# A change to a kernel

A Trainium2 kernel in raw Bass. Each change is traced through the code before it is run; then its result is given, and at the end why.

## The inputs

From the reference program:

~~~python
kernel_name = 'mk_lm_tower_d1_tok_ids1024_r4_4e2a29'
~~~

The reference program's inputs, by name, type and shape:

~~~text
x: int32 [4, 512]
L0_tok_weight: float32 [256, 50257]
L0_tok_bias: float32 [256]
L0_attn_x_r: float32 [1, 1, 256]
L0_attn_x_w: float32 [1, 1, 256]
L0_attn_x_k: float32 [1, 1, 256]
L0_attn_x_v: float32 [1, 1, 256]
L0_attn_x_a: float32 [1, 1, 256]
L0_attn_x_g: float32 [1, 1, 256]
L0_attn_w0: float32 [1, 1, 256]
L0_attn_w1: float32 [256, 64]
L0_attn_w2: float32 [64, 256]
L0_attn_a0: float32 [1, 1, 256]
L0_attn_a1: float32 [256, 64]
L0_attn_a2: float32 [64, 256]
L0_attn_v0: float32 [1, 1, 256]
L0_attn_v1: float32 [256, 32]
L0_attn_v2: float32 [32, 256]
L0_attn_g1: float32 [256, 128]
L0_attn_g2: float32 [128, 256]
L0_attn_k_k: float32 [1, 1, 256]
L0_attn_k_a: float32 [1, 1, 256]
L0_attn_r_k: float32 [4, 64]
L0_attn_Wr: float32 [256, 256]
L0_attn_Wk: float32 [256, 256]
L0_attn_Wv: float32 [256, 256]
L0_attn_Wo: float32 [256, 256]
L0_attn_ln_w: float32 [256]
L0_attn_ln_b: float32 [256]
L0_ffn_w_red: float32 [256, 16]
L0_ffn_wg: float32 [8, 16]
L0_ffn_W1: float32 [8, 256, 512]
L0_ffn_b1: float32 [8, 512]
L0_ffn_W2: float32 [8, 512, 256]
L0_ffn_b2: float32 [8, 256]
~~~

## The kernel

This version passes the check below. Parts that the changes do not touch are left out, as marked.

~~~python
from contextlib import ExitStack
import concourse.bass as bass
from concourse import mybir
F32 = mybir.dt.float32
U32 = mybir.dt.uint32
ALU = mybir.AluOpType
ACT = mybir.ActivationFunctionType
AX = mybir.AxisListType
B, T, C = 4, 512, 256
H, HS = 4, 64
L = 32
TILES = T // L
CH = 4
SLABS = TILES // CH
BLK = CH * B
NT = BLK * L
UN = 2 * CH * 2
E, HID, G = 8, 512, 16
HC = HID // 128
DECAY = -0.6065306597126334
LN_EPS, GN_EPS = 1e-5, 0.00064
VECS = ["x_r", "x_w", "x_k", "x_v", "x_a", "x_g", "w0", "a0", "v0", "k_k", "k_a", "r_k", "ln_w", "ln_b"]
CONSTS = [("ident", 128), ("ones_bd", 128), ("mean_bd", 128), ("strict_bd", 128), ("upto", L), ("pairs", L),
          ("eye", L), ("low", 4 * L), ("half", 2), ("iota", E)]
def build(nc, table, tokens, tok_bias, cvec, consts, W, w1, w2, a1, a2, v1, v2, g1, g2, w_red, wg, W1, b1, W2, b2, out):
    ctx = ExitStack()
    with ctx:
        def sem(name):
            return ctx.enter_context(nc.semaphore(name))
        at = [0]
        WORDS = 52000
        arena = ctx.enter_context(nc.sbuf_tensor("arena", [128, WORDS], F32))
        def carve(*dims):
            n = 1
            for d in dims:
                n *= d
            flat = arena[:, at[0]:at[0] + n]
            at[0] += n
            assert at[0] <= WORDS, at[0]
            if len(dims) == 1:
                return flat
            names = "abcdef"[:len(dims)]
            return flat.rearrange(f"p ({' '.join(names)}) -> p {' '.join(names)}",
                                  **{k: d for k, d in zip(names[:-1], dims[:-1])})
        res = carve(TILES, C)
        cst = {}
# ... lines 47 to 54 left out
        eps_ln = carve(1)
        eps_gn = carve(1)
        ids = carve(TILES).bitcast(U32)
        ident = cst["ident"]
        shared = at[0]
        bias_rows = carve(C)
        w_sb = {k: carve(2, C) for k in "rkvo"}
        w1_sb, a1_sb, v1_sb, g1_sb = carve(2, 64), carve(2, 64), carve(2, 32), carve(2, 128)
        w2_sb, a2_sb, v2_sb, g2_sb = carve(C), carve(C), carve(C), carve(C)
        xT = carve(2, CH + 1, B * L)
        def over(start, *dims):
            keep = at[0]
            at[0] = start
            buf = carve(*dims)
            at[0] = keep
            return buf
# ... lines 71 to 109 left out
        xn2 = carve(TILES, C)
        xT2 = carve(2, TILES * 128)
        red = carve(TILES * 128)
        logits, ex, onehot, picked = carve(TILES, E), carve(TILES, E), carve(TILES, E), carve(TILES, E)
        top, topf = carve(TILES, E), carve(TILES, E)
        topi = carve(TILES, E).bitcast(U32)
        esum, score = carve(TILES), carve(TILES)
        pickedT = carve(TILES * 128)
        wred_sb = carve(2, G)
        wg_sb, wgn, wgsq, wgT = carve(G), carve(G), carve(G), carve(E)
        wgs = carve(2)
        b1_sb = carve(E, HC)
        b2_sb = carve(C)
        W1_sb = [carve(2, HID) for _ in range(2)]
        W2_sb = [carve(HC, C) for _ in range(2)]
        hT = [carve(HC, NT) for _ in range(2)]
        ps = ctx.enter_context(nc.psum_tensor("ps", [128, 8, 512], F32))
        names = """consts_in weights_in ids_in rows_in ffn_in wexp_in0 wexp_in1 biased stats1_ok mom1_ok sd1_ok zeroed rstd1_ok
        xn_ok xT_ps xT_carry xT_ok xx_ok mix_ok  k_ps r_ps v_ps lv_ps lw_ps vg_ps la_ps w_ps lg_ps a_ps g_ps
        k_ok r_ok v_ok lv_ok lw_ok vg_ok la_ok w_ok lg_ok a_ok g_ok
        kk_ok sq_ok nrm_ps nrm_ok nmax_ok ninv_ok kkn_ok scan_ok prod_ok invp_ok t1_ok k2_ok rkr_ok rt_ps rtv_ok
        vd_ok vs_ok v2_ok vbd_ok ar_ok abd_ok bn_ok bbd_ok kbd_ok m_ps tok_ps tok_ok vcmp_ok
        masks_ok u0_ok x_ps x_ok t_ps t_ok u_ok ubd_ok
        w_ps_c w_ok_c sa_ps sa_ok sabd_ok s_ps y_ps s_sum s_ok sbd_ok yT_ok mean_ps yd_ok ysq_ok var_ps ysd_ok
        yinv_ok yz1 yz2 yz3 z_ok o_ps slab_ok
        stats2_ok mom2_ok sd2_ok rstd2_ok xn2_ok xT2_ps xT2_ok red_ps red_ok wgsq_ok wgsum_ok wgsd_ok wgmax_ok wginv_ok wgn_ok
        wgT_ps wgT_ok lg2_ps lg2_ok topv_ok topi_ok topf_ok onehot_ok dif_ok exp_ok esum_ok score_ok picked_ok
        pT_ps pT_ok b2_ps b2_ok h_ps h_ok o2_ps o2_ok  out_done""".split()
        s = {n: sem(n) for n in names}
        block = ctx.enter_context(nc.Block())
        def unit(p, c, b):
            return (p * CH + c) * 2 + b // 2
        @block.sync
        def _(sp):
            at_c = 0
            for name, width in CONSTS:
                sp.dma_start(cst[name], consts[:, at_c:at_c + width]).then_inc(s["consts_in"], 16)
                at_c += width
            sp.dma_start(cv, cvec[:, :]).then_inc(s["consts_in"], 16)
            sp.dma_start(bias_rows, tok_bias[:, :]).then_inc(s["consts_in"], 16)
            for n, key in enumerate("rkvo"):
                sp.dma_start(w_sb[key], W[n]).then_inc(s["weights_in"], 16)
            for dst, src in ((w1_sb, w1), (a1_sb, a1), (v1_sb, v1), (g1_sb, g1)):
                sp.dma_start(dst, src[:, :, :]).then_inc(s["weights_in"], 16)
            for dst, src, rows in ((w2_sb, w2, 64), (a2_sb, a2, 64), (v2_sb, v2, 32), (g2_sb, g2, 128)):
                sp.dma_start(dst[0:rows, :], src[:, :]).then_inc(s["weights_in"], 16)
            sp.wait_ge(s["slab_ok"], SLABS + 1)
            sp.dma_start(wred_sb, w_red[:, :, :]).then_inc(s["ffn_in"], 16)
            sp.dma_start(wg_sb[0:E, :], wg[:, :]).then_inc(s["ffn_in"], 16)
            sp.dma_start(b1_sb, b1[:, :, :]).then_inc(s["ffn_in"], 16)
            sp.dma_start(b2_sb[0:E, :], b2[:, :]).then_inc(s["ffn_in"], 16)
            for e in range(E):
                if e >= 2:
                    sp.wait_ge(s["o2_ps"], (e - 1) * TILES)
                sp.dma_start(W1_sb[e % 2], W1[e]).then_inc(s[f"wexp_in{e % 2}"], 16)
                sp.dma_start(W2_sb[e % 2], W2[e]).then_inc(s[f"wexp_in{e % 2}"], 16)
            for t in range(TILES):
                sp.wait_ge(s["o2_ok"], (E - 1) * TILES + t + 1)
                sp.dma_start(out[t], res[:, t, :]).then_inc(s["out_done"], 16)
            sp.wait_ge(s["out_done"], 16 * TILES)
        @block.gpsimd
        def _(pool):
            pool.dma_start(ids, tokens[:, :]).then_inc(s["ids_in"], 16)
            pool.wait_ge(s["ids_in"], 16)
            for t in range(TILES):
                pool.indirect_dma_start(out=res[:, t, :], out_offset=None, in_=table[:, :],
                                        in_offset=bass.IndirectOffsetOnAxis(ap=ids[:, t:t + 1], axis=0)
                                        ).then_inc(s["rows_in"], 16)
            with pool.Fori(0, SLABS) as i:
                n = i + 1
                pool.wait_ge(s["v_ok"], n)
                pool.wait_ge(s["slab_ok"], n)
                nc.gpsimd.tensor_tensor(v2nd, v, v, ALU.subtract).then_inc(s["vd_ok"], 1)
                pool.wait_ge(s["vd_ok"], n)
                pool.wait_ge(s["vg_ok"], n)
                nc.gpsimd.tensor_tensor(v2nd, v2nd, vgate, ALU.mult).then_inc(s["vs_ok"], 1)
                pool.wait_ge(s["vs_ok"], n)
                nc.gpsimd.tensor_tensor(v2nd, v2nd, v, ALU.add).then_inc(s["v2_ok"], 1)
        @block.scalar
        def _(act):
            act.wait_ge(s["mom1_ok"], 1)
            nc.scalar.activation(stdev, moments[:, :, 1], ACT.Sqrt, bias=eps_ln).then_inc(s["sd1_ok"], 1)
            act.wait_ge(s["zeroed"], 1)
            act.wait_ge(s["consts_in"], 16 * (len(CONSTS) + 2))
            with act.Fori(0, SLABS) as i:
                n = i + 1
                act.wait_ge(s["xT_ps"], n)
                nc.scalar.copy(xT[:, :, 0, :], xT[:, :, CH, :]).then_inc(s["xT_carry"], 1)
                act.wait_ge(s["xT_carry"], n)
                nc.scalar.copy(xT[:, :, 1:CH + 1, :], ps[:, 0:2, :].rearrange("p a (c t) -> p a c t", c=CH)).then_inc(s["xT_ok"], 1)
# ... lines 200 to 209 left out
                def sigmoid2(dst, bank, bias, ready, done):
                    act.wait_ge(s[ready], n)
                    nc.scalar.activation(dst[:, 0, :], ps[:, bank, :], ACT.Sigmoid, bias=vec[bias][:, 0:1])
                    nc.scalar.activation(dst[:, 1, :], ps[:, bank + 1, :], ACT.Sigmoid, bias=vec[bias][:, 1:2]).then_inc(s[done], 1)
# ... lines 214 to 272 left out
            act.wait_ge(s["wgsum_ok"], 1)
            nc.scalar.activation(wgs[0:E, 1:2], wgs[0:E, 0:1], ACT.Sqrt).then_inc(s["wgsd_ok"], 1)
            for t in range(0, TILES, CH):
                act.wait_ge(s["xT2_ps"], t // CH + 1)
                nc.scalar.copy(xT2[:, :, t * 128:(t + CH) * 128], ps[:, 0:2, :]).then_inc(s["xT2_ok"], 1)
            for t in range(SLABS):
                act.wait_ge(s["red_ps"], t + 1)
                nc.scalar.copy(red[0:G, t * NT:(t + 1) * NT], ps[0:G, 2 + t % 2, :]).then_inc(s["red_ok"], 1)
            act.wait_ge(s["dif_ok"], 1)
            nc.scalar.activation(ex, ex, ACT.Exp).then_inc(s["exp_ok"], 1)
            for e in range(E):
                for sl in range(SLABS):
                    g = e * SLABS + sl
                    if g >= 2:
                        act.wait_ge(s["o2_ps"], CH * (g - 1))
                    for m in range(HC):
                        act.wait_ge(s["h_ps"], g * HC + m + 1)
                        nc.scalar.activation(hT[g % 2][:, m, :], ps[:, m % 4, :], ACT.Gelu,
                                             bias=b1_sb[:, e, m:m + 1]).then_inc(s["h_ok"], 1)
        @block.vector
        def _(dve):
            V = nc.vector
            V.memset(eps_ln, LN_EPS)
            V.memset(eps_gn, GN_EPS).then_inc(s["slab_ok"], 1)
            V.memset(scan_keep, 1.0)
            V.memset(state, 0.0)
# ... lines 299 to 301 left out
            for buf in (a_bd, b_bd, k_bd, v_bd, u_bd):
                last = V.memset(buf, 0.0)
            last.then_inc(s["zeroed"], 1)
            dve.wait_ge(s["zeroed"], 1)
            V.memset(scan_keep.rearrange("p (b t) -> p b t", t=L)[:, :, 0:1], 0.0).then_inc(s["zeroed"], 1)
# ... lines 307 to 310 left out
                V.tensor_tensor(res[:, t, :], res[:, t, :], bias_rows, ALU.add).then_inc(s["biased"], 1)
# ... lines 312 to 321 left out
            with dve.Fori(0, SLABS) as i:
# ... lines 323 to 395 left out
                def per_unit(mask):
                    return mask.unsqueeze(1).broadcast_to([128, UN, L])
# ... lines 398 to 405 left out
                V.tensor_tensor(u_c, u_c, per_unit(cst["eye"]), ALU.add).then_inc(s["u_ok"], 1)
# ... lines 407 to 444 left out
                dve.wait_ge(s["yz2"], n)
                V.tensor_tensor(yd, yd, rtv, ALU.add).then_inc(s["yz3"], 1)
                dve.wait_ge(s["yz3"], n)
                V.tensor_tensor(tmp, yd, gate, ALU.mult).then_inc(s["z_ok"], 1)
                dve.wait_ge(s["o_ps"], n)
                rows = res[:, bass.ds(i * CH, CH), :].rearrange("p t c -> p (t c)")
                V.tensor_tensor(rows, ps[:, 4:6, :].rearrange("p a x -> p (a x)"), rows, ALU.add).then_inc(s["slab_ok"], 1)
            dve.wait_ge(s["slab_ok"], SLABS + 1)
            for t in range(TILES):
                V.bn_stats(stats[:, t, :], res[:, t, :]).then_inc(s["stats2_ok"], 1)
            for t in range(TILES):
                dve.wait_ge(s["stats2_ok"], t + 1)
                last = V.bn_aggr(moments[:, t, :], stats[:, t, :])
            last.then_inc(s["mom2_ok"], 1)
            dve.wait_ge(s["ffn_in"], 64)
            V.tensor_tensor(wgsq[0:E, :], wg_sb[0:E, :], wg_sb[0:E, :], ALU.mult).then_inc(s["wgsq_ok"], 1)
            dve.wait_ge(s["wgsq_ok"], 1)
            V.reduce_sum(wgs[0:E, 0:1], wgsq[0:E, :], axis=AX.X).then_inc(s["wgsum_ok"], 1)
            dve.wait_ge(s["sd2_ok"], 1)
            V.reciprocal(rstd, stdev).then_inc(s["rstd2_ok"], 1)
            dve.wait_ge(s["rstd2_ok"], 1)
            for t in range(TILES):
                V.tensor_scalar(xn2[:, t, :], res[:, t, :], moments[:, t, 0:1], rstd[:, t:t + 1],
                                ALU.subtract, ALU.mult).then_inc(s["xn2_ok"], 1)
            dve.wait_ge(s["wgsd_ok"], 1)
            V.tensor_scalar(wgs[0:E, 1:2], wgs[0:E, 1:2], 1e-4, None, ALU.max).then_inc(s["wgmax_ok"], 1)
            dve.wait_ge(s["wgmax_ok"], 1)
            V.reciprocal(wgs[0:E, 0:1], wgs[0:E, 1:2]).then_inc(s["wginv_ok"], 1)
            dve.wait_ge(s["wginv_ok"], 1)
            V.tensor_scalar(wgn[0:E, :], wg_sb[0:E, :], wgs[0:E, 0:1], None, ALU.mult).then_inc(s["wgn_ok"], 1)
            dve.wait_ge(s["wgT_ps"], 1)
            V.tensor_copy(wgT[0:G, :], ps[0:G, 4, 0:E]).then_inc(s["wgT_ok"], 1)
            dve.wait_ge(s["lg2_ps"], 1)
            V.tensor_copy(logits, ps[:, 5, 0:TILES * E].rearrange("p (t e) -> p t e", e=E)).then_inc(s["lg2_ok"], 1)
            dve.wait_ge(s["lg2_ok"], 1)
            for t in range(TILES):
                V.max(top[:, t, :], logits[:, t, :]).then_inc(s["topv_ok"], 1)
            for t in range(TILES):
                dve.wait_ge(s["topv_ok"], t + 1)
                last = V.max_index(topi[:, t, :], top[:, t, :], logits[:, t, :])
            last.then_inc(s["topi_ok"], 1)
            V.tensor_tensor(ex, logits, top[:, :, 0:1].broadcast_to([128, TILES, E]), ALU.subtract).then_inc(s["dif_ok"], 1)
            dve.wait_ge(s["topi_ok"], 1)
            V.tensor_copy(topf[:, :, 0:1], topi[:, :, 0:1]).then_inc(s["topf_ok"], 1)
            dve.wait_ge(s["topf_ok"], 1)
            V.tensor_tensor(onehot, cst["iota"].unsqueeze(1).broadcast_to([128, TILES, E]),
                            topf[:, :, 0:1].broadcast_to([128, TILES, E]), ALU.is_equal).then_inc(s["onehot_ok"], 1)
            dve.wait_ge(s["exp_ok"], 1)
            V.reduce_sum(esum, ex, axis=AX.X).then_inc(s["esum_ok"], 1)
            dve.wait_ge(s["esum_ok"], 1)
            V.reciprocal(score, esum).then_inc(s["score_ok"], 1)
            dve.wait_ge(s["score_ok"], 1)
            dve.wait_ge(s["onehot_ok"], 1)
            V.tensor_tensor(picked, onehot, score.unsqueeze(2).broadcast_to([128, TILES, E]), ALU.mult).then_inc(s["picked_ok"], 1)
            dve.wait_ge(s["picked_ok"], 1)
            for t in range(0, TILES, CH):
                dve.wait_ge(s["pT_ps"], t // CH + 1)
                V.tensor_copy(pickedT[0:E, t * 128:(t + CH) * 128], ps[0:E, 6, :]).then_inc(s["pT_ok"], 1)
            for t in range(TILES):
                dve.wait_ge(s["b2_ps"], t + 1)
                V.tensor_tensor(res[:, t, :], ps[:, 4 + t % 2, 0:C], res[:, t, :], ALU.add).then_inc(s["b2_ok"], 1)
            for e in range(E):
                for t in range(TILES):
                    g = e * TILES + t
                    dve.wait_ge(s["o2_ps"], g + 1)
                    if e == 0:
                        dve.wait_ge(s["b2_ok"], t + 1)
                    else:
                        dve.wait_ge(s["o2_ok"], g - TILES + 1)
                    V.scalar_tensor_tensor(out=res[:, t, :], in0=ps[:, 4 + g % 4, 0:C], scalar=picked[:, t, e:e + 1],
                                           in1=res[:, t, :], op0=ALU.mult, op1=ALU.add).then_inc(s["o2_ok"], 1)
        @block.tensor
        def _(pe):
            mm = nc.tensor.matmul
            pe.wait_ge(s["consts_in"], 16 * (len(CONSTS) + 2))
            pe.wait_ge(s["weights_in"], 16 * 12)
            pe.wait_ge(s["zeroed"], 1)
            with pe.Fori(0, SLABS) as i:
                n = i + 1
# ... lines 524 to 528 left out
                def full(w, src, bank):
                    for m in range(2):
                        for kt in range(2):
                            last = mm(ps[:, bank + m, :], w[:, kt, m * 128:(m + 1) * 128], src[:, kt, :], start=kt == 0, stop=kt == 1)
                    return last
                def down(w, src, bank, rows):
                    for kt in range(2):
                        last = mm(ps[0:rows, bank, :], w[:, kt, :], src[:, kt, :], start=kt == 0, stop=kt == 1)
                    return last
                def up(w, src, bank, rows):
                    for m in range(2):
                        last = mm(ps[:, bank + m, :], w[0:rows, m * 128:(m + 1) * 128], src[0:rows, :], start=True, stop=True)
                    return last
# ... lines 542 to 668 left out
                last.then_inc(s["o_ps"], 1)
            pe.wait_ge(s["slab_ok"], SLABS + 1)
            for t in range(0, TILES, CH):
                pe.wait_ge(s["xn2_ok"], t + CH)
                if t:
                    pe.wait_ge(s["xT2_ok"], t // CH)
                for p in range(2):
                    for c in range(CH):
                        last = nc.tensor.transpose(ps[:, p, c * 128:(c + 1) * 128], xn2[:, t + c, p * 128:(p + 1) * 128], ident)
                last.then_inc(s["xT2_ps"], 1)
            pe.wait_ge(s["ffn_in"], 64)
            for t in range(SLABS):
                pe.wait_ge(s["xT2_ok"], t + 1)
                if t >= 2:
                    pe.wait_ge(s["red_ok"], t - 1)
                for p in range(2):
                    last = mm(ps[0:G, 2 + t % 2, :], wred_sb[:, p, :], xT2[:, p, t * NT:(t + 1) * NT], start=p == 0, stop=p == 1)
                last.then_inc(s["red_ps"], 1)
            pe.wait_ge(s["wgn_ok"], 1)
            nc.tensor.transpose(ps[0:G, 4, 0:E], wgn[0:E, :], ident[0:E, 0:E]).then_inc(s["wgT_ps"], 1)
            pe.wait_ge(s["wgT_ok"], 1)
            pe.wait_ge(s["red_ok"], SLABS)
            for t in range(TILES):
                last = mm(ps[:, 5, t * E:(t + 1) * E], red[0:G, t * 128:(t + 1) * 128], wgT[0:G, :], start=True, stop=True)
            last.then_inc(s["lg2_ps"], 1)
            pe.wait_ge(s["picked_ok"], 1)
            for t in range(0, TILES, CH):
                if t:
                    pe.wait_ge(s["pT_ok"], t // CH)
                for c in range(CH):
                    last = nc.tensor.transpose(ps[0:E, 6, c * 128:(c + 1) * 128], picked[:, t + c, :], ident)
                last.then_inc(s["pT_ps"], 1)
            for t in range(TILES):
                pe.wait_ge(s["pT_ok"], t // CH + 1)
                if t >= 2:
                    pe.wait_ge(s["b2_ok"], t - 1)
                mm(ps[:, 4 + t % 2, 0:C], pickedT[0:E, t * 128:(t + 1) * 128], b2_sb[0:E, :], start=True, stop=True).then_inc(s["b2_ps"], 1)
            pe.wait_ge(s["b2_ok"], TILES)
            GROUPS = E * SLABS
            def hidden(g):
                e, sl = g // SLABS, g % SLABS
                if sl == 0:
                    pe.wait_ge(s[f"wexp_in{e % 2}"], 32 * (e // 2 + 1))
                for m in range(HC):
                    if g:
                        pe.wait_ge(s["h_ok"], (g - 1) * HC + m + 1)
                    for kt in range(2):
                        last = mm(ps[:, m, :], W1_sb[e % 2][:, kt, m * 128:(m + 1) * 128], xT2[:, kt, sl * NT:(sl + 1) * NT],
                                  start=kt == 0, stop=kt == 1)
                    last.then_inc(s["h_ps"], 1)
            def project(g):
                e, sl = g // SLABS, g % SLABS
                pe.wait_ge(s["h_ok"], (g + 1) * HC)
                for c in range(CH):
                    t = g * CH + c
                    if t >= 4:
                        pe.wait_ge(s["o2_ok"], t - 3)
                    for m in range(HC):
                        last = mm(ps[:, 4 + t % 4, 0:C], hT[g % 2][:, m, c * 128:(c + 1) * 128], W2_sb[e % 2][:, m, :],
                                  start=m == 0, stop=m == HC - 1)
                    last.then_inc(s["o2_ps"], 1)
            hidden(0)
            for g in range(1, GROUPS):
                hidden(g)
                project(g - 1)
            project(GROUPS - 1)
def kernel(**inputs):
    import numpy as np
    import concourse.bacc as bacc
    from concourse.bass_utils import run_bass_kernel_spmd
    a = {name: np.asarray(value) for name, value in inputs.items()}
    P = "L0_attn_"
    def two(w):
        return np.ascontiguousarray(w.reshape(2, 128, -1).transpose(1, 0, 2))
    row = np.arange(128)
    t = row % L
    col = np.arange(L)
    f = np.float32
    bd64 = (row[:, None] // 64 == row[None, :] // 64).astype(f)
    strict = (t[:, None] < col[None, :]).astype(f)
    low = [((t[:, None] // w == col[None, :] // w) & (t[:, None] % w >= w // 2) & (col[None, :] % w < w // 2)).astype(f)
           for w in (4, 8, 16, 32)]
    made = {
        "ident": np.eye(128, dtype=f), "ones_bd": bd64, "mean_bd": bd64 / f(HS),
        "strict_bd": ((row[:, None] // L == row[None, :] // L) & (t[:, None] < row[None, :] % L)).astype(f),
        "upto": (t[:, None] <= col[None, :]).astype(f),
        "pairs": strict * (t[:, None] // 2 == col[None, :] // 2).astype(f),
        "eye": (t[:, None] == col[None, :]).astype(f),
        "low": np.concatenate(low, axis=1),
        "half": (row[:, None] // L % 2 == np.arange(2)[None, :]).astype(f),
        "iota": np.broadcast_to(np.arange(E, dtype=f), (128, E)),
    }
    arrays = {
        "table": np.ascontiguousarray(a["L0_tok_weight"].T),
        "tokens": np.ascontiguousarray(a["x"].reshape(B, TILES, L).transpose(0, 2, 1).reshape(128, TILES)).view(np.uint32),
        "tok_bias": np.ascontiguousarray(np.broadcast_to(a["L0_tok_bias"], (128, C))),
        "cvec": np.ascontiguousarray(np.concatenate([a[P + v].reshape(2, 128).T for v in VECS], axis=1)),
        "consts": np.ascontiguousarray(np.concatenate([made[name] for name, _ in CONSTS], axis=1)),
        "W": np.stack([two(a[P + "W" + c]) for c in "rkvo"]),
        "w1": two(a[P + "w1"]), "w2": a[P + "w2"], "a1": two(a[P + "a1"]), "a2": a[P + "a2"],
        "v1": two(a[P + "v1"]), "v2": a[P + "v2"], "g1": two(a[P + "g1"]), "g2": a[P + "g2"],
        "w_red": two(a["L0_ffn_w_red"]), "wg": a["L0_ffn_wg"],
        "W1": np.ascontiguousarray(a["L0_ffn_W1"].reshape(E, 2, 128, HID).transpose(0, 2, 1, 3)),
        "b1": np.ascontiguousarray(a["L0_ffn_b1"].reshape(E, HC, 128).transpose(2, 0, 1)),
        "W2": np.ascontiguousarray(a["L0_ffn_W2"].reshape(E, HC, 128, C).transpose(0, 2, 1, 3)),
        "b2": a["L0_ffn_b2"],
    }
    arrays = {name: np.ascontiguousarray(value) for name, value in arrays.items()}
    nc = bacc.Bacc("TRN2", target_bir_lowering=False, num_devices=1)
    args = [nc.dram_tensor(name, value.shape, mybir.dt.from_np(value.dtype), kind="ExternalInput").ap()
            for name, value in arrays.items()]
    args.append(nc.dram_tensor("out", (TILES, 128, C), F32, kind="ExternalOutput").ap())
    build(nc, *args)
    got = run_bass_kernel_spmd(nc, [arrays], core_ids=[0]).results[0]["out"]
    return np.ascontiguousarray(np.asarray(got).reshape(TILES, B, L, C).transpose(1, 0, 2, 3).reshape(B, T, C))
~~~

## The check

Each version is built for the chip and then run in the instruction-level simulator with its race detector on. The run must end, and the outputs must be finite and agree with the reference within bounds. A version can fail by a data race, a semaphore race, a deadlock, NaN or inf, wrong values, a read of memory that it has not written, or a refusal by the build. The simulator fills memory that was never written with NaN and refuses most reads of bytes that still belong to an earlier tile.

## Change 1, to the kernel above

~~~diff
--- before.py
+++ after.py
@@ -17,12 +17,17 @@
 UN = 2 * CH * 2
 E, HID, G = 8, 512, 16
 HC = HID // 128
+ROUTE = """wgsq wgmax wginv lg2 topi topf count scan_t more start tiles end base passed start2 place place2 place3 owner owner2 esum""".split()
+SORTED = TILES + E
 DECAY = -0.6065306597126334
 LN_EPS, GN_EPS = 1e-5, 0.00064
 VECS = ["x_r", "x_w", "x_k", "x_v", "x_a", "x_g", "w0", "a0", "v0", "k_k", "k_a", "r_k", "ln_w", "ln_b"]
 CONSTS = [("ident", 128), ("ones_bd", 128), ("mean_bd", 128), ("strict_bd", 128), ("upto", L), ("pairs", L),
-          ("eye", L), ("low", 4 * L), ("half", 2), ("iota", E)]
-def build(nc, table, tokens, tok_bias, cvec, consts, W, w1, w2, a1, a2, v1, v2, g1, g2, w_red, wg, W1, b1, W2, b2, out):
+          ("eye", L), ("low", 4 * L), ("half", 2), ("iota", E),
+          ("before", 128), ("tile_rows", TILES), ("tile_no", SORTED)]
+def after(step):
+    return ROUTE.index(step) + 1
+def build(nc, table, tokens, tok_bias, cvec, consts, W, w1, w2, a1, a2, v1, v2, g1, g2, w_red, wg, W1, b1, W2, b2, sorted_x, sorted_o, out):
     ctx = ExitStack()
     with ctx:
         def sem(name):
@@ -55,6 +60,7 @@
         eps_ln = carve(1)
         eps_gn = carve(1)
         ids = carve(TILES).bitcast(U32)
+        zero_row = carve(C)
         ident = cst["ident"]
         shared = at[0]
         bias_rows = carve(C)
@@ -118,13 +124,27 @@
         wred_sb = carve(2, G)
         wg_sb, wgn, wgsq, wgT = carve(G), carve(G), carve(G), carve(E)
         wgs = carve(2)
-        b1_sb = carve(E, HC)
         b2_sb = carve(C)
-        W1_sb = [carve(2, HID) for _ in range(2)]
-        W2_sb = [carve(HC, C) for _ in range(2)]
-        hT = [carve(HC, NT) for _ in range(2)]
+        W1_sb = carve(E * 2 * HID)
+        W2_sb = carve(E * HC * C)
+        b1_sb = carve(E * HID)
+        ones_sb = carve(128)
+        keep_e = carve(E * TILES)
+        count, upto_t, start_t = carve(E, TILES), carve(E, TILES), carve(E, TILES)
+        more, tiles_e, end_e, base_e = carve(E, TILES), carve(E), carve(E), carve(E)
+        place_e, place_f = carve(TILES, E), carve(TILES)
+        place = carve(TILES).bitcast(U32)
+        passed, owner_f = carve(SORTED, E), carve(SORTED)
+        owner = carve(SORTED).bitcast(U32)
+        x_s = [carve(C) for _ in range(2)]
+        x_sT = [carve(2, 128) for _ in range(2)]
+        h_pre = [carve(HID) for _ in range(2)]
+        h_act = [carve(HID) for _ in range(2)]
+        hT = [carve(HC, 128) for _ in range(2)]
+        o_s = [carve(C) for _ in range(2)]
+        back = carve(TILES, C)
         ps = ctx.enter_context(nc.psum_tensor("ps", [128, 8, 512], F32))
-        names = """consts_in weights_in ids_in rows_in ffn_in wexp_in0 wexp_in1 biased stats1_ok mom1_ok sd1_ok zeroed rstd1_ok
+        names = """route consts_in weights_in ids_in rows_in ffn_in wexp_in0 wexp_in1 biased stats1_ok mom1_ok sd1_ok zeroed rstd1_ok
         xn_ok xT_ps xT_carry xT_ok xx_ok mix_ok  k_ps r_ps v_ps lv_ps lw_ps vg_ps la_ps w_ps lg_ps a_ps g_ps
         k_ok r_ok v_ok lv_ok lw_ok vg_ok la_ok w_ok lg_ok a_ok g_ok
         kk_ok sq_ok nrm_ps nrm_ok nmax_ok ninv_ok kkn_ok scan_ok prod_ok invp_ok t1_ok k2_ok rkr_ok rt_ps rtv_ok
@@ -132,9 +152,11 @@
         masks_ok u0_ok x_ps x_ok t_ps t_ok u_ok ubd_ok
         w_ps_c w_ok_c sa_ps sa_ok sabd_ok s_ps y_ps s_sum s_ok sbd_ok yT_ok mean_ps yd_ok ysq_ok var_ps ysd_ok
         yinv_ok yz1 yz2 yz3 z_ok o_ps slab_ok
-        stats2_ok mom2_ok sd2_ok rstd2_ok xn2_ok xT2_ps xT2_ok red_ps red_ok wgsq_ok wgsum_ok wgsd_ok wgmax_ok wginv_ok wgn_ok
-        wgT_ps wgT_ok lg2_ps lg2_ok topv_ok topi_ok topf_ok onehot_ok dif_ok exp_ok esum_ok score_ok picked_ok
-        pT_ps pT_ok b2_ps b2_ok h_ps h_ok o2_ps o2_ok  out_done""".split()
+        stats2_ok mom2_ok sd2_ok rstd2_ok xn2_ok xT2_ps xT2_ok red_ps red_ok  wgsum_ok wgsd_ok   wgn_ok
+        wgT_ps wgT_ok lg2_ps  topv_ok   onehot_ok dif_ok exp_ok  score_ok picked_ok
+        pT_ps pT_ok b2_ps b2_ok zero_ok cleared ffn_set wexp_in tot_ps
+                place_u    owner_u
+        scattered xs_in0 xs_in1 xsT_ps xsT_ok h_ps pre_ok act_ok hT_ps hT_ok o2_ps o2_ok o_out0 o_out1 back_in final_ok out_done""".split()
         s = {n: sem(n) for n in names}
         block = ctx.enter_context(nc.Block())
         def unit(p, c, b):
@@ -151,20 +173,37 @@
                 sp.dma_start(w_sb[key], W[n]).then_inc(s["weights_in"], 16)
             for dst, src in ((w1_sb, w1), (a1_sb, a1), (v1_sb, v1), (g1_sb, g1)):
                 sp.dma_start(dst, src[:, :, :]).then_inc(s["weights_in"], 16)
+            sp.wait_ge(s["zero_ok"], 1)
+            sp.dma_start(sorted_x.rearrange("(q p) c -> p q c", p=128),
+                         zero_row.unsqueeze(1).broadcast_to([128, SORTED, C])).then_inc(s["cleared"], 16)
             for dst, src, rows in ((w2_sb, w2, 64), (a2_sb, a2, 64), (v2_sb, v2, 32), (g2_sb, g2, 128)):
                 sp.dma_start(dst[0:rows, :], src[:, :]).then_inc(s["weights_in"], 16)
             sp.wait_ge(s["slab_ok"], SLABS + 1)
             sp.dma_start(wred_sb, w_red[:, :, :]).then_inc(s["ffn_in"], 16)
             sp.dma_start(wg_sb[0:E, :], wg[:, :]).then_inc(s["ffn_in"], 16)
-            sp.dma_start(b1_sb, b1[:, :, :]).then_inc(s["ffn_in"], 16)
             sp.dma_start(b2_sb[0:E, :], b2[:, :]).then_inc(s["ffn_in"], 16)
             for e in range(E):
-                if e >= 2:
-                    sp.wait_ge(s["o2_ps"], (e - 1) * TILES)
-                sp.dma_start(W1_sb[e % 2], W1[e]).then_inc(s[f"wexp_in{e % 2}"], 16)
-                sp.dma_start(W2_sb[e % 2], W2[e]).then_inc(s[f"wexp_in{e % 2}"], 16)
-            for t in range(TILES):
-                sp.wait_ge(s["o2_ok"], (E - 1) * TILES + t + 1)
+                sp.dma_start(W1_sb[:, e * 2 * HID:(e + 1) * 2 * HID], W1[e]).then_inc(s["wexp_in"], 16)
+                sp.dma_start(W2_sb[:, e * HC * C:(e + 1) * HC * C], W2[e]).then_inc(s["wexp_in"], 16)
+            sp.dma_start(b1_sb, b1[:, :]).then_inc(s["wexp_in"], 16)
+            sp.wait_ge(s["scattered"], 16 * TILES)
+            for q in range(2):
+                sp.dma_start(x_s[q], sorted_x[q * 128:(q + 1) * 128, :]).then_inc(s[f"xs_in{q}"], 16)
+            with sp.Fori(0, SORTED // 2 - 1) as j:
+                for b in range(2):
+                    q = 2 * j + b
+                    sp.wait_ge(s["xsT_ps"], q + 1)
+                    sp.dma_start(x_s[b], sorted_x[bass.ds((q + 2) * 128, 128), :]).then_inc(s[f"xs_in{b}"], 16)
+                for b in range(2):
+                    q = 2 * j + b
+                    sp.wait_ge(s["o2_ok"], q + 1)
+                    sp.dma_start(sorted_o[bass.ds(q * 128, 128), :], o_s[b]).then_inc(s[f"o_out{b}"], 16)
+            for b in range(2):
+                q = SORTED - 2 + b
+                sp.wait_ge(s["o2_ok"], q + 1)
+                sp.dma_start(sorted_o[q * 128:(q + 1) * 128, :], o_s[b]).then_inc(s[f"o_out{b}"], 16)
+            for t in range(TILES):
+                sp.wait_ge(s["final_ok"], t + 1)
                 sp.dma_start(out[t], res[:, t, :]).then_inc(s["out_done"], 16)
             sp.wait_ge(s["out_done"], 16 * TILES)
         @block.gpsimd
@@ -185,6 +224,18 @@
                 nc.gpsimd.tensor_tensor(v2nd, v2nd, vgate, ALU.mult).then_inc(s["vs_ok"], 1)
                 pool.wait_ge(s["vs_ok"], n)
                 nc.gpsimd.tensor_tensor(v2nd, v2nd, v, ALU.add).then_inc(s["v2_ok"], 1)
+            pool.wait_ge(s["cleared"], 16)
+            pool.wait_ge(s["place_u"], 1)
+            pool.wait_ge(s["xn2_ok"], TILES)
+            for t in range(TILES):
+                pool.indirect_dma_start(out=sorted_x[:, :], out_offset=bass.IndirectOffsetOnAxis(ap=place[:, t:t + 1], axis=0),
+                                        in_=xn2[:, t, :], in_offset=None).then_inc(s["scattered"], 16)
+            for b in range(2):
+                pool.wait_ge(s[f"o_out{b}"], 16 * (SORTED // 2))
+            for t in range(TILES):
+                pool.indirect_dma_start(out=back[:, t, :], out_offset=None, in_=sorted_o[:, :],
+                                        in_offset=bass.IndirectOffsetOnAxis(ap=place[:, t:t + 1], axis=0)
+                                        ).then_inc(s["back_in"], 16)
         @block.scalar
         def _(act):
             act.wait_ge(s["mom1_ok"], 1)
@@ -280,18 +331,33 @@
                 nc.scalar.copy(red[0:G, t * NT:(t + 1) * NT], ps[0:G, 2 + t % 2, :]).then_inc(s["red_ok"], 1)
             act.wait_ge(s["dif_ok"], 1)
             nc.scalar.activation(ex, ex, ACT.Exp).then_inc(s["exp_ok"], 1)
-            for e in range(E):
-                for sl in range(SLABS):
-                    g = e * SLABS + sl
-                    if g >= 2:
-                        act.wait_ge(s["o2_ps"], CH * (g - 1))
-                    for m in range(HC):
-                        act.wait_ge(s["h_ps"], g * HC + m + 1)
-                        nc.scalar.activation(hT[g % 2][:, m, :], ps[:, m % 4, :], ACT.Gelu,
-                                             bias=b1_sb[:, e, m:m + 1]).then_inc(s["h_ok"], 1)
+            def copy_x(q, b):
+                act.wait_ge(s["xsT_ps"], q + 1)
+                if not isinstance(q, int) or q >= 2:
+                    act.wait_ge(s["h_ps"], q - 1 if isinstance(q, int) else q + 0 - 1)
+                nc.scalar.copy(x_sT[b], ps[:, b, 0:256].rearrange("p (a t) -> p a t", a=2)).then_inc(s["xsT_ok"], 1)
+            def gelu_h(q, b):
+                act.wait_ge(s["pre_ok"], q + 1)
+                nc.scalar.activation(h_act[b], h_pre[b], ACT.Gelu).then_inc(s["act_ok"], 1)
+            def copy_h(q, b):
+                act.wait_ge(s["hT_ps"], q + 1)
+                nc.scalar.copy(hT[b], ps[:, 4 + b, :].rearrange("p (a t) -> p a t", a=HC)).then_inc(s["hT_ok"], 1)
+            copy_x(0, 0)
+            gelu_h(0, 0)
+            copy_x(1, 1)
+            copy_h(0, 0)
+            gelu_h(1, 1)
+            with act.Fori(0, SORTED // 2 - 1) as j:
+                for b in range(2):
+                    q = 2 * j + b + 1
+                    copy_x(q + 1, b)
+                    copy_h(q, 1 - b)
+                    gelu_h(q + 1, b)
+            copy_h(SORTED - 1, 1)
         @block.vector
         def _(dve):
             V = nc.vector
+            V.memset(zero_row, 0.0).then_inc(s["zero_ok"], 1)
             V.memset(eps_ln, LN_EPS)
             V.memset(eps_gn, GN_EPS).then_inc(s["slab_ok"], 1)
             V.memset(scan_keep, 1.0)
@@ -450,15 +516,19 @@
                 rows = res[:, bass.ds(i * CH, CH), :].rearrange("p t c -> p (t c)")
                 V.tensor_tensor(rows, ps[:, 4:6, :].rearrange("p a x -> p (a x)"), rows, ALU.add).then_inc(s["slab_ok"], 1)
             dve.wait_ge(s["slab_ok"], SLABS + 1)
+            V.memset(ones_sb, 1.0)
+            V.memset(keep_e, 1.0).then_inc(s["ffn_set"], 1)
+            dve.wait_ge(s["ffn_set"], 1)
+            V.memset(keep_e.rearrange("p (e t) -> p e t", t=TILES)[:, :, 0:1], 0.0).then_inc(s["ffn_set"], 1)
             for t in range(TILES):
                 V.bn_stats(stats[:, t, :], res[:, t, :]).then_inc(s["stats2_ok"], 1)
             for t in range(TILES):
                 dve.wait_ge(s["stats2_ok"], t + 1)
                 last = V.bn_aggr(moments[:, t, :], stats[:, t, :])
             last.then_inc(s["mom2_ok"], 1)
-            dve.wait_ge(s["ffn_in"], 64)
-            V.tensor_tensor(wgsq[0:E, :], wg_sb[0:E, :], wg_sb[0:E, :], ALU.mult).then_inc(s["wgsq_ok"], 1)
-            dve.wait_ge(s["wgsq_ok"], 1)
+            dve.wait_ge(s["ffn_in"], 48)
+            V.tensor_tensor(wgsq[0:E, :], wg_sb[0:E, :], wg_sb[0:E, :], ALU.mult).then_inc(s["route"], 1)
+            dve.wait_ge(s["route"], after("wgsq"))
             V.reduce_sum(wgs[0:E, 0:1], wgsq[0:E, :], axis=AX.X).then_inc(s["wgsum_ok"], 1)
             dve.wait_ge(s["sd2_ok"], 1)
             V.reciprocal(rstd, stdev).then_inc(s["rstd2_ok"], 1)
@@ -467,31 +537,67 @@
                 V.tensor_scalar(xn2[:, t, :], res[:, t, :], moments[:, t, 0:1], rstd[:, t:t + 1],
                                 ALU.subtract, ALU.mult).then_inc(s["xn2_ok"], 1)
             dve.wait_ge(s["wgsd_ok"], 1)
-            V.tensor_scalar(wgs[0:E, 1:2], wgs[0:E, 1:2], 1e-4, None, ALU.max).then_inc(s["wgmax_ok"], 1)
-            dve.wait_ge(s["wgmax_ok"], 1)
-            V.reciprocal(wgs[0:E, 0:1], wgs[0:E, 1:2]).then_inc(s["wginv_ok"], 1)
-            dve.wait_ge(s["wginv_ok"], 1)
+            V.tensor_scalar(wgs[0:E, 1:2], wgs[0:E, 1:2], 1e-4, None, ALU.max).then_inc(s["route"], 1)
+            dve.wait_ge(s["route"], after("wgmax"))
+            V.reciprocal(wgs[0:E, 0:1], wgs[0:E, 1:2]).then_inc(s["route"], 1)
+            dve.wait_ge(s["route"], after("wginv"))
             V.tensor_scalar(wgn[0:E, :], wg_sb[0:E, :], wgs[0:E, 0:1], None, ALU.mult).then_inc(s["wgn_ok"], 1)
             dve.wait_ge(s["wgT_ps"], 1)
             V.tensor_copy(wgT[0:G, :], ps[0:G, 4, 0:E]).then_inc(s["wgT_ok"], 1)
             dve.wait_ge(s["lg2_ps"], 1)
-            V.tensor_copy(logits, ps[:, 5, 0:TILES * E].rearrange("p (t e) -> p t e", e=E)).then_inc(s["lg2_ok"], 1)
-            dve.wait_ge(s["lg2_ok"], 1)
+            V.tensor_copy(logits, ps[:, 5, 0:TILES * E].rearrange("p (t e) -> p t e", e=E)).then_inc(s["route"], 1)
+            dve.wait_ge(s["route"], after("lg2"))
             for t in range(TILES):
                 V.max(top[:, t, :], logits[:, t, :]).then_inc(s["topv_ok"], 1)
             for t in range(TILES):
                 dve.wait_ge(s["topv_ok"], t + 1)
                 last = V.max_index(topi[:, t, :], top[:, t, :], logits[:, t, :])
-            last.then_inc(s["topi_ok"], 1)
+            last.then_inc(s["route"], 1)
             V.tensor_tensor(ex, logits, top[:, :, 0:1].broadcast_to([128, TILES, E]), ALU.subtract).then_inc(s["dif_ok"], 1)
-            dve.wait_ge(s["topi_ok"], 1)
-            V.tensor_copy(topf[:, :, 0:1], topi[:, :, 0:1]).then_inc(s["topf_ok"], 1)
-            dve.wait_ge(s["topf_ok"], 1)
+            dve.wait_ge(s["route"], after("topi"))
+            V.tensor_copy(topf[:, :, 0:1], topi[:, :, 0:1]).then_inc(s["route"], 1)
+            dve.wait_ge(s["route"], after("topf"))
             V.tensor_tensor(onehot, cst["iota"].unsqueeze(1).broadcast_to([128, TILES, E]),
                             topf[:, :, 0:1].broadcast_to([128, TILES, E]), ALU.is_equal).then_inc(s["onehot_ok"], 1)
+            dve.wait_ge(s["ffn_set"], 2)
+            dve.wait_ge(s["tot_ps"], 1)
+            V.tensor_copy(count, ps[:, 4, 128:256].rearrange("p (t e) -> p e t", e=E)).then_inc(s["route"], 1)
+            dve.wait_ge(s["route"], after("count"))
+            V.tensor_tensor_scan(upto_t.rearrange("p e t -> p (e t)"), keep_e, count.rearrange("p e t -> p (e t)"), 0.0,
+                                 ALU.mult, ALU.add).then_inc(s["route"], 1)
+            dve.wait_ge(s["route"], after("scan_t"))
+            V.tensor_tensor(more, cst["tile_rows"].unsqueeze(1).broadcast_to([128, E, TILES]),
+                            upto_t[:, :, TILES - 1:TILES].broadcast_to([128, E, TILES]), ALU.is_lt).then_inc(s["route"], 1)
+            V.tensor_tensor(start_t, upto_t, count, ALU.subtract).then_inc(s["route"], 1)
+            dve.wait_ge(s["route"], after("more"))
+            V.reduce_sum(tiles_e, more, axis=AX.X).then_inc(s["route"], 1)
+            dve.wait_ge(s["route"], after("tiles"))
+            V.tensor_tensor_scan(end_e, ones_sb[:, 0:E], tiles_e, 0.0, ALU.mult, ALU.add).then_inc(s["route"], 1)
+            dve.wait_ge(s["route"], after("end"))
+            V.tensor_tensor(base_e, end_e, tiles_e, ALU.subtract).then_inc(s["route"], 1)
+            V.tensor_tensor(passed, end_e.unsqueeze(1).broadcast_to([128, SORTED, E]),
+                            cst["tile_no"].unsqueeze(2).broadcast_to([128, SORTED, E]), ALU.is_le).then_inc(s["route"], 1)
+            dve.wait_ge(s["route"], after("base"))
+            V.scalar_tensor_tensor(out=start_t, in0=base_e.unsqueeze(2).broadcast_to([128, E, TILES]), scalar=128.0, in1=start_t,
+                                   op0=ALU.mult, op1=ALU.add).then_inc(s["route"], 1)
+            dve.wait_ge(s["route"], after("start2"))
+            V.tensor_tensor(place_e, ps[:, 4, 0:128].rearrange("p (t e) -> p t e", e=E), start_t.rearrange("p e t -> p t e"),
+                            ALU.add).then_inc(s["route"], 1)
+            dve.wait_ge(s["route"], after("place"))
+            V.tensor_tensor(place_e, place_e, onehot, ALU.mult).then_inc(s["route"], 1)
+            dve.wait_ge(s["route"], after("place2"))
+            V.reduce_sum(place_f, place_e, axis=AX.X).then_inc(s["route"], 1)
+            dve.wait_ge(s["route"], after("place3"))
+            V.tensor_copy(place, place_f).then_inc(s["place_u"], 1)
+            dve.wait_ge(s["route"], after("passed"))
+            V.reduce_sum(owner_f, passed, axis=AX.X).then_inc(s["route"], 1)
+            dve.wait_ge(s["route"], after("owner"))
+            V.tensor_scalar(owner_f, owner_f, float(E - 1), None, ALU.min).then_inc(s["route"], 1)
+            dve.wait_ge(s["route"], after("owner2"))
+            V.tensor_copy(owner, owner_f).then_inc(s["owner_u"], 1)
             dve.wait_ge(s["exp_ok"], 1)
-            V.reduce_sum(esum, ex, axis=AX.X).then_inc(s["esum_ok"], 1)
-            dve.wait_ge(s["esum_ok"], 1)
+            V.reduce_sum(esum, ex, axis=AX.X).then_inc(s["route"], 1)
+            dve.wait_ge(s["route"], after("esum"))
             V.reciprocal(score, esum).then_inc(s["score_ok"], 1)
             dve.wait_ge(s["score_ok"], 1)
             dve.wait_ge(s["onehot_ok"], 1)
@@ -503,16 +609,34 @@
             for t in range(TILES):
                 dve.wait_ge(s["b2_ps"], t + 1)
                 V.tensor_tensor(res[:, t, :], ps[:, 4 + t % 2, 0:C], res[:, t, :], ALU.add).then_inc(s["b2_ok"], 1)
-            for e in range(E):
-                for t in range(TILES):
-                    g = e * TILES + t
-                    dve.wait_ge(s["o2_ps"], g + 1)
-                    if e == 0:
-                        dve.wait_ge(s["b2_ok"], t + 1)
-                    else:
-                        dve.wait_ge(s["o2_ok"], g - TILES + 1)
-                    V.scalar_tensor_tensor(out=res[:, t, :], in0=ps[:, 4 + g % 4, 0:C], scalar=picked[:, t, e:e + 1],
-                                           in1=res[:, t, :], op0=ALU.mult, op1=ALU.add).then_inc(s["o2_ok"], 1)
+            def pre(q, b):
+                e = dve.value_load(owner[0:1, bass.ds(q, 1)], min_val=0, max_val=E - 1)
+                dve.wait_ge(s["h_ps"], q + 1)
+                V.tensor_tensor(h_pre[b], ps[:, 2 + b, :], b1_sb[:, bass.ds(e * HID, HID)], ALU.add).then_inc(s["pre_ok"], 1)
+            def result(q, b):
+                dve.wait_ge(s["o2_ps"], q + 1)
+                if not isinstance(q, int) or q >= 2:
+                    dve.wait_ge(s[f"o_out{b}"], 16 * (q // 2) if isinstance(q, int) else (q - b) * 8)
+                V.tensor_copy(o_s[b], ps[:, 6 + b, 0:C]).then_inc(s["o2_ok"], 1)
+            dve.wait_ge(s["wexp_in"], 16 * (2 * E + 1))
+            dve.wait_ge(s["owner_u"], 1)
+            pre(0, 0)
+            pre(1, 1)
+            result(0, 0)
+            pre(2, 0)
+            result(1, 1)
+            with dve.Fori(1, SORTED // 2 - 1) as j:
+                for b in range(2):
+                    q = 2 * j + b
+                    pre(q + 1, 1 - b)
+                    result(q, b)
+            pre(SORTED - 1, 1)
+            result(SORTED - 2, 0)
+            result(SORTED - 1, 1)
+            for t in range(TILES):
+                dve.wait_ge(s["back_in"], 16 * (t + 1))
+                V.scalar_tensor_tensor(out=res[:, t, :], in0=back[:, t, :], scalar=score[:, t:t + 1], in1=res[:, t, :],
+                                       op0=ALU.mult, op1=ALU.add).then_inc(s["final_ok"], 1)
         @block.tensor
         def _(pe):
             mm = nc.tensor.matmul
@@ -676,7 +800,7 @@
                     for c in range(CH):
                         last = nc.tensor.transpose(ps[:, p, c * 128:(c + 1) * 128], xn2[:, t + c, p * 128:(p + 1) * 128], ident)
                 last.then_inc(s["xT2_ps"], 1)
-            pe.wait_ge(s["ffn_in"], 64)
+            pe.wait_ge(s["ffn_in"], 48)
             for t in range(SLABS):
                 pe.wait_ge(s["xT2_ok"], t + 1)
                 if t >= 2:
@@ -691,6 +815,11 @@
             for t in range(TILES):
                 last = mm(ps[:, 5, t * E:(t + 1) * E], red[0:G, t * 128:(t + 1) * 128], wgT[0:G, :], start=True, stop=True)
             last.then_inc(s["lg2_ps"], 1)
+            pe.wait_ge(s["onehot_ok"], 1)
+            pe.wait_ge(s["wgT_ok"], 1)
+            mm(ps[:, 4, 0:128], cst["before"], onehot.rearrange("p t e -> p (t e)"), start=True, stop=True)
+            mm(ps[:, 4, 128:256], ones_sb, onehot.rearrange("p t e -> p (t e)"), start=True, stop=True).then_inc(s["tot_ps"], 1)
+            pe.wait_ge(s["route"], after("place"))
             pe.wait_ge(s["picked_ok"], 1)
             for t in range(0, TILES, CH):
                 if t:
@@ -704,34 +833,53 @@
                     pe.wait_ge(s["b2_ok"], t - 1)
                 mm(ps[:, 4 + t % 2, 0:C], pickedT[0:E, t * 128:(t + 1) * 128], b2_sb[0:E, :], start=True, stop=True).then_inc(s["b2_ps"], 1)
             pe.wait_ge(s["b2_ok"], TILES)
-            GROUPS = E * SLABS
-            def hidden(g):
-                e, sl = g // SLABS, g % SLABS
-                if sl == 0:
-                    pe.wait_ge(s[f"wexp_in{e % 2}"], 32 * (e // 2 + 1))
+            pe.wait_ge(s["wexp_in"], 16 * (2 * E + 1))
+            def up_x(q, b):
+                pe.wait_ge(s[f"xs_in{b}"], 16 * (q // 2 + 1) if isinstance(q, int) else (q - b) * 8 + 16)
+                if not isinstance(q, int) or q >= 2:
+                    pe.wait_ge(s["xsT_ok"], q - 1)
+                for p in range(2):
+                    last = nc.tensor.transpose(ps[:, b, p * 128:(p + 1) * 128], x_s[b][:, p * 128:(p + 1) * 128], ident)
+                last.then_inc(s["xsT_ps"], 1)
+            def up_h(q, b):
+                pe.wait_ge(s["xsT_ok"], q + 1)
+                if not isinstance(q, int) or q >= 2:
+                    pe.wait_ge(s["pre_ok"], q - 1)
+                e = pe.value_load(owner[0:1, bass.ds(q, 1)], min_val=0, max_val=E - 1)
+                for p in range(2):
+                    last = mm(ps[:, 2 + b, :], x_sT[b][:, p, :], W1_sb[:, bass.ds(e * (2 * HID) + p * HID, HID)], start=p == 0, stop=p == 1)
+                last.then_inc(s["h_ps"], 1)
+            def turn_h(q, b):
+                pe.wait_ge(s["act_ok"], q + 1)
+                if not isinstance(q, int) or q >= 2:
+                    pe.wait_ge(s["hT_ok"], q - 1)
                 for m in range(HC):
-                    if g:
-                        pe.wait_ge(s["h_ok"], (g - 1) * HC + m + 1)
-                    for kt in range(2):
-                        last = mm(ps[:, m, :], W1_sb[e % 2][:, kt, m * 128:(m + 1) * 128], xT2[:, kt, sl * NT:(sl + 1) * NT],
-                                  start=kt == 0, stop=kt == 1)
-                    last.then_inc(s["h_ps"], 1)
-            def project(g):
-                e, sl = g // SLABS, g % SLABS
-                pe.wait_ge(s["h_ok"], (g + 1) * HC)
-                for c in range(CH):
-                    t = g * CH + c
-                    if t >= 4:
-                        pe.wait_ge(s["o2_ok"], t - 3)
-                    for m in range(HC):
-                        last = mm(ps[:, 4 + t % 4, 0:C], hT[g % 2][:, m, c * 128:(c + 1) * 128], W2_sb[e % 2][:, m, :],
-                                  start=m == 0, stop=m == HC - 1)
-                    last.then_inc(s["o2_ps"], 1)
-            hidden(0)
-            for g in range(1, GROUPS):
-                hidden(g)
-                project(g - 1)
-            project(GROUPS - 1)
+                    last = nc.tensor.transpose(ps[:, 4 + b, m * 128:(m + 1) * 128], h_act[b][:, m * 128:(m + 1) * 128], ident)
+                last.then_inc(s["hT_ps"], 1)
+            def down_h(q, b):
+                pe.wait_ge(s["hT_ok"], q + 1)
+                if not isinstance(q, int) or q >= 2:
+                    pe.wait_ge(s["o2_ok"], q - 1)
+                e = pe.value_load(owner[0:1, bass.ds(q, 1)], min_val=0, max_val=E - 1)
+                for m in range(HC):
+                    last = mm(ps[:, 6 + b, 0:C], hT[b][:, m, :], W2_sb[:, bass.ds(e * (HC * C) + m * C, C)], start=m == 0, stop=m == HC - 1)
+                last.then_inc(s["o2_ps"], 1)
+            pe.wait_ge(s["owner_u"], 1)
+            up_x(0, 0)
+            up_h(0, 0)
+            up_x(1, 1)
+            up_h(1, 1)
+            turn_h(0, 0)
+            down_h(0, 0)
+            with pe.Fori(0, SORTED // 2 - 1) as j:
+                for b in range(2):
+                    q = 2 * j + b + 1
+                    up_x(q + 1, b)
+                    up_h(q + 1, b)
+                    turn_h(q, 1 - b)
+                    down_h(q, 1 - b)
+            turn_h(SORTED - 1, 1)
+            down_h(SORTED - 1, 1)
 def kernel(**inputs):
     import numpy as np
     import concourse.bacc as bacc
@@ -756,6 +904,9 @@
         "eye": (t[:, None] == col[None, :]).astype(f),
         "low": np.concatenate(low, axis=1),
         "half": (row[:, None] // L % 2 == np.arange(2)[None, :]).astype(f),
+        "before": (row[:, None] < row[None, :]).astype(f),
+        "tile_rows": np.broadcast_to(128 * np.arange(TILES, dtype=f), (128, TILES)),
+        "tile_no": np.broadcast_to(np.arange(SORTED, dtype=f), (128, SORTED)),
         "iota": np.broadcast_to(np.arange(E, dtype=f), (128, E)),
     }
     arrays = {
@@ -769,7 +920,7 @@
         "v1": two(a[P + "v1"]), "v2": a[P + "v2"], "g1": two(a[P + "g1"]), "g2": a[P + "g2"],
         "w_red": two(a["L0_ffn_w_red"]), "wg": a["L0_ffn_wg"],
         "W1": np.ascontiguousarray(a["L0_ffn_W1"].reshape(E, 2, 128, HID).transpose(0, 2, 1, 3)),
-        "b1": np.ascontiguousarray(a["L0_ffn_b1"].reshape(E, HC, 128).transpose(2, 0, 1)),
+        "b1": np.ascontiguousarray(np.broadcast_to(a["L0_ffn_b1"].reshape(1, E * HID), (128, E * HID))),
         "W2": np.ascontiguousarray(a["L0_ffn_W2"].reshape(E, HC, 128, C).transpose(0, 2, 1, 3)),
         "b2": a["L0_ffn_b2"],
     }
@@ -777,6 +928,7 @@
     nc = bacc.Bacc("TRN2", target_bir_lowering=False, num_devices=1)
     args = [nc.dram_tensor(name, value.shape, mybir.dt.from_np(value.dtype), kind="ExternalInput").ap()
             for name, value in arrays.items()]
+    args += [nc.dram_tensor(name, (SORTED * 128, C), F32, kind="Internal").ap() for name in ("sorted_x", "sorted_o")]
     args.append(nc.dram_tensor("out", (TILES, 128, C), F32, kind="ExternalOutput").ap())
     build(nc, *args)
     got = run_bass_kernel_spmd(nc, [arrays], core_ids=[0]).results[0]["out"]
~~~

### Trace

1. The hunks, in order.
- Constants: `ROUTE` (21 names), `SORTED` = 24, three new consts, `after()`, and `build` gains `sorted_x, sorted_o`.
- Carves: `zero_row` goes before `shared`. Expert weights become flat and resident, and routing tables, double buffers and `back` are added.
- Semaphores: `route` replaces several names, and pipeline names are added.
- SP: clears `sorted_x`, loads all weights, streams `x_s`, stores `o_s`.
- Pool: 16 scatters, then 16 gathers.
- ACT: `copy_x`, `gelu_h`, `copy_h`.
- DVE: `zero_row`, ones and keep memsets, routing arithmetic, `pre`/`result`, final add.
- PE: two count matmuls on bank 4, then a four-stage pipeline on banks 0-7.
- Host: new consts, b1 broadcast over partitions, two Internal DRAM tensors.

2. Host order. The dict runs ..., `W1`, `b1`, `W2`, `b2`, then sorted_x, sorted_o, out, which matches the signature. Consts are concatenated by `for name, _ in CONSTS`, so the order inside `made` is irrelevant. Waits use `len(CONSTS) + 2`. Closed.

3. Space. FFN carves from `xn2` on, in words: 4096+4096+2048+896+32+2048+32+56+2+256 = 13562. Adding 8192+8192+4096 gives 34042, and the routing tables bring it to 35234. The pipeline buffers add 4608 and `back` 4096, for 43938. The printed persistent carves (res 4096, consts 914, zero_row 256 and small ones) are about 5300. The sum is near 49300 of 52000 if the region starts at `shared`; the line that resets `at[0]` is left out. Names in the semaphore list total about 150, under the 256 on the core, of which some are reserved.

4. Does `route` match `ROUTE`? DVE increments in order: wgsq 1, wgmax 2, wginv 3, lg2 4, topi 5, topf 6, count 7, scan_t 8, more 9, start 10, tiles 11, end 12, base 13, passed 14, start2 15, place 16, place2 17, place3 18, owner 19, owner2 20, esum 21. Every one is a VectorE instruction, and the Trainium skill's PSUM page calls that queue strict FIFO. Wait 9 covers `more` while `start` follows it, and wait 13 covers `start_t` (10) before start2 reads it. Equal in every place.

5. Routing values. `before[k,p] = k<p` as lhsT gives the rank of a row within its tile, and `ones_sb` gives totals. `keep_e` is zero at t=0, so the scan restarts per expert, and `upto - count` is exclusive. `more` counts 128t' < total, which is ceil(total/128). The sum is at most 16+7 = 23 ≤ 24. `base = end - tiles`, and `place = rank + start + 128*base`. `owner` counts `end <= q`, capped at 7. Indices are unique and lie below 3072, so the skill's warning about repeated scatter indices does not apply. `ones_sb` is set before `onehot` on DVE, and PE waits `onehot_ok`.

6. Bank 4. Both count matmuls use `start=True`. The second clears bits, not data, and nothing accumulates. Earlier `wgT` was read before `wgT_ok`. DVE reads bank 4 for `count` and `place`, and PE waits `after("place")` = 16 before the b2 matmuls write banks 4/5. DVE reaches 16 needing only `tot_ps`, so there is no cycle. `place_e` has one PSUM input. Closed.

7. DRAM clear. `zero_row` is written first, and SP waits `zero_ok`. Pool waits `cleared` 16, `place_u` and all `xn2_ok`. SP waits `scattered` = 256, the full total of 16 DMAs, before reading. Rows never scattered hold zeros, so no NaN arises. Source broadcast repeats are allowed.

8. SP loop counts. Loads 0 and 1 come first; j=0..10 loads 2..23. Stores are 0..21 in the loop, then 22 and 23. Each `xs_in` and `o_out` ends at 192, and Pool waits 16*12 = 192. Load q+2 goes into `x_s[b]` after `xsT_ps >= q+1`, with at most one load in flight per semaphore. `o_out` likewise: `result(q)` waits 16*(q//2), for example q=5 in the loop: (5-1)*8 = 32, stores 1 and 3.

9. Pipeline, first trips. PE: X0 H0 X1 H1 T0 D0 X2 H2 T1 D1 X3 H3 T2 D2. ACT: cx0 g0 cx1 ch0 g1 cx2 ch1 g2 cx3 ch2 g3. DVE: p0 p1 r0 p2 r1 p3 r2. H0 needs cx0; g0 needs p0, which needs H0; H1 needs cx1; T0 needs g0; D0 needs ch0. H2 needs cx2, after g1, after p1. X4 needs SP past stores 0 and 1, i.e. `o2_ok` 2, which D1 and r1 give before X3. No cycle.

10. Middle and last. For q=11, H11 waits `xsT_ok` 12 and `pre_ok` 10. Loops: PE q=1..22 then T23 D23; ACT to g23 then ch23; DVE Fori(1,11) covers r2..r21 and p3..p22, then p23 r22 r23. All reach 24.

11. Buffer reuse. `h_pre[b]` at p(q): `h_ps` q+1 implies cx(q), issued on ACT after g(q-1), so g(q-2) has read it. `h_act[b]` at g(q) follows ch(q-1), which waits T(q-1). `x_sT[b]`: cx(q) waits `h_ps` q-1. `hT[b]`: ch(q) waits T(q), after D(q-2) on PE, and the skill's TensorE page says matmuls complete in program order. PSUM: bank b by `xsT_ok` q-1, 2+b by `pre_ok`, 4+b by `hT_ok`, 6+b by `o2_ok`. First uses: banks 0-3 by `xT2_ok`/`red_ok`, 4/5 by `b2_ok` TILES, 6 by `pT_ok` 4.

12. Expert slices. W1 offset e*1024+p*512 and W2 e*1024+m*256 match the loaded layouts. PE and DVE both wait `wexp_in` 16*17 (8+8+1 DMAs) and `owner_u` before `value_load`. Is the load `W1_sb[:, ...1024]` from `W1[e]` of [128,2,512] accepted? Element counts agree and the source merges, but whether the builder demands equal shapes is not shown. Open, small.

13. Final add. `res` after the b2 add: PE waited `b2_ok` TILES before the pipeline, and DVE waited on its `h_ps`, so the read is ordered. `score` precedes too, and b2 is still weighted through `picked`.

14. `back_in`. Pool issues 16 gathers on one semaphore, and DVE waits `16 * (t + 1)` for each t. Can other gathers meet that wait? The Trainium skill's DMA page warns that two in-flight DMAs sharing a semaphore can satisfy 16·(k+1) before DMA k lands. On silicon that is a real exposure. These gathers share one Pool queue with the same shape; whether the detector treats that queue as ordered is not stated. The analogous DVE wait on `rows_in` is left out, so it settles nothing. Open.

15. Weighing. Arithmetic, counts, reuse and progress all close. The main exposure is the staged `back_in` wait, a possible semaphore race rather than one certain on every schedule; the shape mismatch on the W1/W2 loads is second. The riskiest pipelined access, the overwrite of `h_pre`, is closed by ACT order through `xsT_ok`. The forecast is a pass, with a semaphore race as the chief alternative.

Verdict before the run: it passes the check (chance of passing: 62 in 100).

### Result

The version failed with a semaphore race.

~~~text
SemaphoreRace: DVE (I-1341) waits for semaphore $247 back_in >= 16, which can be met by Pool (I-313) (incremented it to 16) and also by Pool (I-355) (incremented it to 240): on hardware the wait may pass after either.
~~~

## Trying a fix

Step 14 found it: `back_in` counts 16 Pool gathers, and the staged DVE wait of 16 accepts either I-313, reaching 16, or I-355, reaching 240. One wait for `16 * TILES` = 256 before the final loop counts every gather.

~~~diff
--- before.py
+++ after.py
@@ -634,6 +634,6 @@
             result(SORTED - 2, 0)
             result(SORTED - 1, 1)
-            for t in range(TILES):
-                dve.wait_ge(s["back_in"], 16 * (t + 1))
+            dve.wait_ge(s["back_in"], 16 * TILES)
+            for t in range(TILES):
                 V.scalar_tensor_tensor(out=res[:, t, :], in0=back[:, t, :], scalar=score[:, t:t + 1], in1=res[:, t, :],
                                        op0=ALU.mult, op1=ALU.add).then_inc(s["final_ok"], 1)
~~~

All 16 gathers are issued without waiting for the final adds, so the count reaches 256 and no increment remains outside the wait. Their common order no longer matters, and no cycle or space is added. `scattered` and `wexp_in` already use full totals, while `xs_in` and `o_out` keep one DMA in flight each. The remaining risk is a value error or a race in the last loop or output stores that this fault hid. Chance of passing: 91 in 100.

The patched version passed the check.

The run confirms that one full-total wait removes the reported race and that the check finds no second fault behind it; the patched version was not run on a chip. The patch cures the fault: 256 needs every gather. It gives up the overlap that the staged waits sought, of the first final adds with the later gathers. The printed code shows no other place to mend.

## Why change 1 failed

The deciding rule is on the Trainium skill's DMA page: DMAs do not complete in issue order, and a wait for 16·(k+1) on a shared semaphore can pass before DMA k has landed. Before the change the tail had no gathers; its adds waited on `o2_ps`, raised by PE's matmuls, which complete in order. On a chip the rule lets DVE read `back[:, t, :]` before it lands, so wrong rows are possible there (not run).

The trace in hindsight. Step 14 found the exposure and quoted the wait, then left it open because "whether the detector treats that queue as ordered is not stated". The DMA page, which the step itself cites, denies completion order within a queue and across the 16 engines.

The printed code also showed the contrast: Pool's `o_out` waits and SP's `scattered` wait ask for full totals, while every `back_in` wait but the last asks for a partial one with up to sixteen gathers in flight. Counting the gathers able to supply the first 16 (sixteen) settled it before the run.

Step 15 then ranked this as merely possible and forecast a pass, though the check fails on a wait that can be met by different increments with no order between them.

Step 12's shape question about the `W1_sb` and `W2_sb` loads was no fault: the patched version keeps those loads and passed.

To carry over. When several DMAs without waits between them increment one semaphore, check that every wait for them asks for the full total with all of them counted; a partial threshold such as `16 * (t + 1)` identifies no particular DMA, even on one queue.
